# A change to a kernel

A Trainium2 kernel in raw Bass. Each change is traced through the code before it is run; then its result is given, and at the end why.

## The inputs

The reference program's inputs, by name, type and shape:

~~~text
x: float32 [2, 2048, 512]
ctx_2048: float32 [2, 77, 1024]
mask_BxS2_ik0: int32 [2, 77]
L0_attn_Wq: float32 [512, 512]
L0_attn_Wkv_short: float32 [512, 1024]
L0_attn_Wkv_long: float32 [512, 1024]
L0_attn_Wo: float32 [512, 512]
L0_attn_mix_weight: float32 []
L0_attn_decay_factor: float32 []
L0_xattn_b: float32 [1]
L0_ffn_w_gate: float32 [1408, 512]
L0_ffn_w_up: float32 [1408, 512]
L0_ffn_w_down: float32 [512, 1408]
~~~

## The kernel

This version passes the check below. Parts that the changes do not touch are left out, as marked.

~~~python
from contextlib import ExitStack
import concourse.bass as bass
from concourse import mybir
F32 = mybir.dt.float32
F16 = mybir.dt.float16
I32 = mybir.dt.int32
U32 = mybir.dt.uint32
ALU = mybir.AluOpType
ACT = mybir.ActivationFunctionType
AX = mybir.AxisListType
P = 128
B, L, H = 2, 2048, 512
NH, HD = 16, 32
KT = H // P
BANK = 512
EPS = 1e-5
class Rises:
    def __init__(self, sem, per_pass, step=1, credit=0):
        self.sem, self.per_pass, self.step, self.credit = sem, per_pass, step, credit
    def at(self, n, k):
        return n * (self.per_pass * self.step) + (self.credit * self.per_pass + k) * self.step
    def before(self, n, k):
        return self.at(n, k) - self.per_pass * self.step
def wait_apart(eng, rises, value, passed):
    eng.wait_ge(rises.sem, value)
    eng.sem_inc(passed, 1)
def give_credit(pool, counts):
    for s in counts:
        if s.credit:
            pool.sem_inc(s.sem, s.credit * s.per_pass * s.step)
# ... lines 31 to 36 left out
def f16_parts(x):
    dims = " ".join("abcde"[:len(x.shape) - 1])
    return x.bitcast(F16).rearrange(f"{dims} (s f) -> {dims} s f", s=2)
class Quantiser:
# ... lines 41 to 45 left out
    def __call__(self, n, src, dst, width, done):
# ... lines 47 to 50 left out
        wide = lambda ap: ap[:, 0:blocks].unsqueeze(2).to_broadcast([P, blocks, FP4])
        t, m = dst, m[:, 0:width]
        def link(ins):
            ins.then_inc(sig.sem, 1)
            self.k += 1
            dve.wait_ge(sig.sem, sig.at(n, self.k))
        link(nc.vector.tensor_reduce(amax[:, 0:blocks], by16(src), AX.X, ALU.max, apply_absolute_value=True))
        link(nc.vector.tensor_scalar(scale[:, 0:blocks], amax[:, 0:blocks], 1.0 / 6.0, 1e-12, ALU.mult, ALU.max))
        link(nc.vector.reciprocal(inv[:, 0:blocks], scale[:, 0:blocks]))
        link(nc.vector.scalar_tensor_tensor(by16(t), by16(src), SHADE, wide(inv), ALU.mult, ALU.mult))
        link(nc.vector.tensor_scalar(m.bitcast(U32), t.bitcast(U32), EXPONENT, None, ALU.bitwise_and))
        link(nc.vector.tensor_scalar(m, m, 1.0, ROUNDER, ALU.max, ALU.mult))
        link(nc.vector.tensor_tensor(t, t, m, ALU.add))
# ... lines 64 to 70 stand in the diff
        dist_i = sb("dist_int", [P, 2, P], I32)
# ... lines 72 to 80 stand in the diff
            sp.dma_start(gates[:, 0:1], mix_weight.to_broadcast([P, 1])).then_inc(gate_in, 16)
# ... lines 82 to 90 stand in the diff
            nc.gpsimd.iota(dist_i[:, 1, :], pattern=[[-1, P]], base=0, channel_multiplier=1).then_inc(counted, 1)
            nc.gpsimd.iota(pos_i[:, :], pattern=[[1, L // P]], base=0, channel_multiplier=L // P).then_inc(counted, 1)
        @block.scalar
        def _(act):
            act.wait_ge(gate_in, 32)
            nc.scalar.activation(gates[:, 2:3], gates[:, 0:1], ACT.Exp, scale=-1.0).then_inc(gate_exp, 1)
        @block.vector
        def _(dve):
            done = [0]
            def link(ins):
                ins.then_inc(linked, 1)
                done[0] += 1
                dve.wait_ge(linked, done[0])
            dve.wait_ge(gate_exp, 1)
            link(nc.vector.tensor_scalar_add(gates[:, 2:3], gates[:, 2:3], 1.0))
            link(nc.vector.reciprocal(gates[:, 3:4], gates[:, 2:3]))
            link(nc.vector.tensor_scalar(gates[:, 4:5], gates[:, 3:4], -1.0, 1.0, ALU.mult, ALU.add))
            link(nc.vector.tensor_scalar(gates[:, 5:6], gates[:, 1:2], -1.0, 1.0, ALU.mult, ALU.add))
            link(nc.vector.tensor_scalar(gates[:, 6:7], gates[:, 5:6], -2.0, None, ALU.mult))
            dve.wait_ge(counted, 3)
            link(nc.vector.tensor_copy(dist[:, :, :], dist_i[:, :, :]))
            link(nc.vector.tensor_scalar(dist[:, :, :], dist[:, :, :], 0.0, gates[:, 6:7], ALU.max, ALU.mult))
            link(nc.vector.tensor_copy(kinkA[:, :], dist[:, 0, :]))
            link(nc.vector.tensor_copy(kinkB[:, 0, :], dist[:, 1, :]))
            link(nc.vector.tensor_tensor(kinkB[:, 1, :], dist[:, 1, :], kinkB[:, 0, :], ALU.subtract))
            link(nc.vector.tensor_copy(pos[:, 0, :], pos_i[:, :]))
            link(nc.vector.tensor_scalar(pos[:, 0, :], pos[:, 0, :], gates[:, 5:6], None, ALU.mult))
            link(nc.vector.tensor_copy(pos16[:, 0, :], pos[:, 0, :]))
            link(nc.vector.tensor_tensor(pos[:, 1, :], pos[:, 0, :], pos16[:, 0, :], ALU.subtract))
            link(nc.vector.tensor_copy(pos16[:, 1, :], pos[:, 1, :]))
# ... lines 121 to 127 stand in the diff
QKT = 3 * H // P
VT = 2 * TG
JOBS = 3
EXTRA = FT - B * NG
DOWN_TILES = (6, FT - 6)
JOB_WIDE = max(H, max(DOWN_TILES) * P)
JOB_AT = ((0, 3, 6, 9, 12, 14), (0, 3, 7, 12, 14, 16), (0, 3, 7))
JOB_TURNED = ((4, 7, 10, 13, 16, 18), (5, 8, 11, 15, 17, 19), (5, 8, 11))
MEASURE, NORM = 5, 9
UPSCALE = 64.0
PRODUCTS = ((0, 0), (0, 1), (1, 0))
# ... lines 139 to 145 stand in the diff
        xT = sb("xn_T_parts", [P, 2, KT, 2, GROUP], F16)
        w_parts = sb("w_qkv_parts", [P, 2, KT, 5 * H], F16)
        parts = sb("qk_parts", [P, 4, 2, GROUP], F16)
        v_heads = sb("v_heads", [P, 2, NH, TG, HD], F32)
        raw = sb("w_raw", [P, 3, JOB_WIDE], F32)
        quant = sb("w_quant", [P, 3, JOB_WIDE], F32)
        down_T = sb("w_down_T", [P, 2, max(DOWN_TILES), P], F16)
        scratch = [sb("wq_amax", [P, JOB_WIDE // FP4], F32), sb("wq_scale", [P, JOB_WIDE // FP4], F32),
                   sb("wq_inv", [P, JOB_WIDE // FP4], F32), sb("wq_m", [P, JOB_WIDE], F32)]
        ident = sb("ident_p", [P, P], F32)
        stats = sb("stats_p", [P, TG, 6], F32)
        mv = sb("mean_var_p", [P, TG, 2], F32)
        std = sb("std_p", [P, TG], F32)
        rstd = sb("rstd_p", [P, TG], F32)
        eps = sb("eps_p", [P, 1], F32)
        tp = ps("transposed_p", [P, 2, BANK], F32)
# ... lines 162 to 167 stand in the diff
        stat = Rises(sem("p_stat"), TG)
        aggr = Rises(sem("p_aggr"), TG)
        rooted = Rises(sem("p_rooted"), 1)
        inverted = Rises(sem("p_inverted"), 1)
        normed = Rises(sem("p_normed"), TG)
        turned = Rises(sem("p_turned"), KT)
        copied = Rises(sem("p_copied"), KT, credit=1)
        copied_lo = Rises(sem("p_copied_lo"), KT, credit=1)
        w_hi = sem("p_weights_hi")
        w_lo = sem("p_weights_lo")
        product = Rises(sem("p_product"), QKT + VT, credit=1)
        hi_done = Rises(sem("p_hi"), QKT)
        lo_done = Rises(sem("p_lo"), QKT)
# ... lines 181 to 187 stand in the diff
        w_turned = Rises(sem("w_turned"), JOBS, credit=1)
        w_copied = Rises(sem("w_copied"), JOBS)
        w_copied_lo = Rises(sem("w_copied_lo"), JOBS)
        down_stored = Rises(sem("w_down_stored"), 2, 16, credit=1)
        block = ctx.enter_context(nc.Block())
        scale = float(HD) ** -0.5
        def is_last(n):
            return isinstance(n, int) and n == B * NG - 1
        def count_before(n):
            return EXTRA if is_last(n) else 0
        def jobs(n, u, left):
            first = u * DOWN_TILES[0]
            tiles = [(0, n, w_gate, 0, H), (1, n, w_up, 0, H), (2, n // 2, w_down, first, DOWN_TILES[u] * P)]
            if left < 2:
                tiles += [(u, B * NG + i, (w_gate, w_up)[u], 0, H) for i in range(EXTRA)]
            return tiles
        def turned_to(kind, row, width, part):
            if kind == 2:
                return down_T[:, part, 0:width // P, :]
            return f16_parts(wgu[:, :, :, :])[:, 0:KT, kind, part, bass.ds(row * P, P)]
        def over_groups(eng, group):
            with nc.Fori(0, B * NG // 2 - 1, engines=[eng.engine], hint_back_edge=True) as m:
                for u in range(2):
                    group(m * 2 + u, u, 2)
            for u in range(2):
                group(B * NG - 2 + u, u, 1 - u)
        def bank_free(eng, n, j):
            k = j - 4
            if k < 0:
                t, a = divmod(k + VT, 2)
                s = (vs_done, vl_done)[a]
                eng.wait_ge(s.sem, s.before(n, t + 1))
            elif k < QKT:
                eng.wait_ge(lo_done.sem, lo_done.at(n, k + 1))
            else:
                t, a = divmod(k - QKT, 2)
                s = (vs_done, vl_done)[a]
                eng.wait_ge(s.sem, s.at(n, t + 1))
        @block.sync
        def _(sp):
            def load_job(n, u, left, k):
                _, row, src, first, width = jobs(n, u, left)[k]
                if k >= 3 or not isinstance(n, int) or n > 0:
                    sp.wait_ge(quantised.sem, quantised.at(n, count_before(n) + k - 2))
                sp.dma_start(raw[:, k % 3, 0:width], src[bass.ds(row * P, P), first * P:first * P + width])\
                    .then_inc(raw_in[k % 3].sem, 16)
            def after_product(n, u, left, m):
                for k in range(len(jobs(n, u, left))):
                    if m == min(JOB_AT[left][k] + 2, QKT + VT - 1):
                        if k + 3 < len(jobs(n, u, left)):
                            load_job(n, u, left, k + 3)
                        elif left:
                            load_job(n + 1, 1 - u, 2, k % 3)
                    if k == 2 and m == JOB_TURNED[left][k] + 2:
                        sp.wait_ge(w_copied_lo.sem, w_copied_lo.at(n, count_before(n) + 3))
                        first, count = u * DOWN_TILES[0], DOWN_TILES[u]
                        for part in range(2):
                            sp.dma_start(f16_parts(wd_scr)[:, first:first + count, part, bass.ds(n // 2 * P, P)],
# ... lines 246 to 251 stand in the diff
                    sp.dma_start(xg[:, u, :, :], group_of(x, n + 2)).then_inc(loaded[u].sem, 16)
                for m in range(QKT):
                    sp.wait_ge(lo_done.sem, lo_done.at(n, m + 1))
                    sp.dma_start(qk_scr[m // KT, bass.ds(n // NG, 1), (m % KT) * P:(m % KT + 1) * P, :,
                                        bass.ds(n % NG, 1), :].rearrange("o p two u n -> (o p) (two u) n"),
                                 parts[:, m % 4, :, :]).then_inc(stored[m % 4].sem, 16)
                    after_product(n, u, left, m)
                for m in range(QKT, QKT + VT):
                    after_product(n, u, left, m)
                for a, done in ((0, vs_done), (1, vl_done)):
                    sp.wait_ge(done.sem, done.at(n, TG))
                    dst = v_scr[a, bass.ds(n // NG * NH, NH), :, bass.ds(n % NG * TG, TG), :]
# ... lines 264 to 270 stand in the diff
        def _(pool):
            give_credit(pool, [copied, copied_lo, product, vs_done, vl_done, w_turned, down_stored] + stored + v_stored)
            nc.gpsimd.memset(ident[:, :], 0.0).then_inc(ident0, 1)
            pool.wait_ge(ident0, 1)
            nc.gpsimd.affine_select(out=ident[:, :], in_=ident[:, :], compare_op=ALU.not_equal, fill=1.0, base=0,
                                    pattern=[[-1, P]], channel_multiplier=1).then_inc(consts, 1)
            nc.gpsimd.memset(eps[:, :], EPS).then_inc(consts, 1)
        @block.vector
        def _(dve):
            def measure(n, u):
                dve.wait_ge(loaded[u].sem, loaded[u].at(n // 2, 1))
                for t in range(TG):
# ... lines 283 to 303 left out
            def weight_jobs(n, u, left, m):
                for k, (kind, row, _, _, width) in enumerate(jobs(n, u, left)):
                    if m == JOB_TURNED[left][k]:
                        number = count_before(n) + k
                        wait_apart(dve, w_copied, w_copied.at(n, number + 1), passed)
                        nc.vector.scalar_tensor_tensor(
                            turned_to(kind, row, width, 1), wt[:, 0:width].rearrange("p (c q) -> p c q", q=P), UPSCALE,
                            turned_to(kind, row, width, 0), ALU.mult, ALU.subtract).then_inc(w_copied_lo.sem, 1)
                for k, (_, _, _, _, width) in enumerate(jobs(n, u, left)):
# ... lines 313 to 320 left out
            def group(n, u, left):
# ... lines 322 to 333 left out
                for t in range(TG):
                    j = QKT + 2 * t + 1
                    dve.wait_ge(product.sem, product.at(n, j + 1))
                    if t == 0:
                        dve.wait_ge(v_stored[1].sem, v_stored[1].before(n, 1))
# ... lines 339 to 353 left out
        def _(act):
# ... lines 355 to 361 left out
            def weight_jobs(n, u, left, m):
                for k, (kind, row, _, _, width) in enumerate(jobs(n, u, left)):
                    if m == JOB_TURNED[left][k]:
# ... lines 365 to 368 left out
                        nc.scalar.activation(turned_to(kind, row, width, 0), wt[:, 0:width].rearrange("p (c q) -> p c q", q=P),
                                             ACT.Copy, scale=UPSCALE).then_inc(w_copied.sem, 1)
            def group(n, u, left):
                for m in range(QKT):
# ... lines 373 to 375 left out
                    s = stored[m % 4]
# ... lines 377 to 382 left out
                for t in range(TG):
                    j = QKT + 2 * t
                    act.wait_ge(product.sem, product.at(n, j + 1))
                    if t == 0:
                        act.wait_ge(v_stored[0].sem, v_stored[0].before(n, 1))
# ... lines 388 to 397 left out
            act.wait_ge(consts, 2)
# ... lines 399 to 405 left out
        def _(pe):
            pe.wait_ge(consts, 2)
# ... lines 408 to 414 left out
            def weight_jobs(n, u, left, m):
                for k, (_, _, _, _, width) in enumerate(jobs(n, u, left)):
                    if m == JOB_TURNED[left][k]:
                        number = count_before(n) + k
                        pe.wait_ge(quantised.sem, quantised.at(n, number + 1))
                        if number or not isinstance(n, int) or n > 0:
# ... lines 421 to 454 left out
KB = L // P
NQ = L // BANK
CHUNKS = KB * NQ
UNITS = 4
PASSES = B * NH // 2
PBUF = 8
TURN = 7
PARTS3 = 3 * HD
NPOS = 6
MROW = PARTS3 + NPOS
# ... lines 465 to 467 left out
WEIGH = 10
MIX = 11
BY_POOL = (0, 1, 3, 5, 7, 9, 11, 13, 14)
BY_DMA = ((2, 6, 10), (4, 8, 12, 15))
ADDS = len(BY_POOL) - 1
POURS = [len(blocks) for blocks in BY_DMA]
COUNT_POURED = (14, KB + 3)
COUNT_ADDED = KB + 1
TAKE_SUMS = 5
def adds_until(kb):
    return max(1, BY_POOL.index(kb))
def chunks_of(i):
# ... lines 480 to 486 stand in the diff
        ps = lambda name, shape, dt: ctx.enter_context(nc.psum_tensor(name, shape, dt))
        sem = lambda name: ctx.enter_context(nc.semaphore(name))
        q_op = [sb(f"q_operand{w}", [P, L], F16) for w in range(UNITS)]
        q_up = [sb(f"q_operand_above{w}", [P, L], F16) if w % 2 == 0 else None for w in range(UNITS)]
        k_op = [sb(f"k_operand{w}", [P, L], F16) for w in range(UNITS)]
        v_op = sb("v_operand", [P, UNITS, KB, HD], F32)
        ones = sb("ones", [P, HD], F32)
        probs = sb("probs_T", [P, PBUF, L], F32)
        added_sum = sb("probs_added", [P, 2, L], F32)
        poured_sum = [sb(f"probs_poured{i}", [P, L], F32) for i in range(2)]
        rowmax = sb("rowmax_parts", [P, 2, KB, NQ], F32)
        negmax = sb("negmax", [P, 2, KB], F32)
        maxT = sb("negmax_T", [KB, 2, P], F16)
        oT = sb("o_T", [P, 2, BANK], F32)
        sums = sb("sums_T", [P, BANK], F32)
        inv = sb("sums_inverse", [P, BANK], F32)
        o_w = sb("o_weighed", [P, 2, BANK], F32)
        o_mix = sb("o_mixed", [P, 2, BANK], F32)
        ident = sb("ident_f32", [P, P], F32)
        ident16 = sb("ident_f16", [P, P], F16)
        pa = ps("scores_qk", [P, 3, BANK], F32)
        pb = ps("scores_kq", [P, 2, BANK], F32)
        po = ps("outputs_T", [P, BANK], F32)
        pc = ps("sums", [P, BANK], F32)
# ... lines 511 to 517 stand in the diff
        scoredA = Rises(sem("a_scored_qk"), UNITS * CHUNKS)
        maxed = Rises(sem("a_maxed"), UNITS * (CHUNKS + 1), credit=1)
        turned = Rises(sem("a_max_turned"), UNITS)
        roundm = Rises(sem("a_max_rounded"), UNITS)
        scoredB = Rises(sem("a_scored_kq"), UNITS * CHUNKS)
        expd = Rises(sem("a_exp"), UNITS * CHUNKS, credit=1)
        summed = Rises(sem("a_pv"), UNITS * KB, credit=1)
        added = Rises(sem("a_added"), UNITS * ADDS, credit=1)
        poured = [Rises(sem(f"a_poured{i}"), UNITS * POURS[i], 16) for i in range(2)]
        counted = Rises(sem("a_counted"), UNITS, credit=1)
        counted_poured = [Rises(sem(f"a_counted_poured{i}"), UNITS, credit=1) for i in range(2)]
        taken = Rises(sem("a_o_taken"), UNITS, credit=1)
        sums_out = Rises(sem("a_sums_out"), UNITS, credit=1)
        inverted = Rises(sem("a_inverted"), UNITS * NQ)
        weighed = Rises(sem("a_weighed"), UNITS, credit=1)
        mixed = Rises(sem("a_mixed"), 2)
        stored = [Rises(sem(f"a_stored{p}"), NQ, 16, credit=1) for p in range(2)]
        block = ctx.enter_context(nc.Block())
        def after(w, n, last, steps=1):
# ... lines 537 to 542 stand in the diff
                p, a = divmod(w, 2)
                head = n * 2 + p
                def scr(which, part):
                    return qk_scr[which, bass.ds(head // NH, 1), bass.ds(head % NH * HD, HD), part, :, :]\
                        .rearrange("o d u n -> (o d) (u n)")
                s = opened[w].sem
                for dst in (q_op[w], q_up[w]) if a == 0 else (q_op[w],):
                    for r, part in enumerate((0, 0, 1)):
                        sp.dma_start(dst[r * HD:(r + 1) * HD, :], scr(0, part)).then_inc(s, 16)
                for r, part in enumerate((0, 1, 0)):
# ... lines 553 to 558 stand in the diff
                sp.wait_ge(roundm.sem, roundm.at(n, w + 1))
                for dst in (q_op[w], q_up[w]) if w % 2 == 0 else (q_op[w],):
                    sp.dma_start(dst[MROW:MROW + 1, :], maxT[:, w % 2, :]).then_inc(maxrow[w].sem, 16)
            def store(p, n):
                sp.wait_ge(mixed.sem, mixed.at(n, p + 1))
                for qt in range(NQ):
                    dst = attn_scr[bass.ds(n * 2 + p, 1), :, qt * BANK:(qt + 1) * BANK]
# ... lines 566 to 584 stand in the diff
                    if after(w, n, last):
                        place_max(*after(w, n, last))
                    if w == 0 and not first:
                        store(1, n - 1)
                    if w == 2:
                        store(0, n)
                    if not last:
                        sp.wait_ge(scoredB.sem, scoredB.at(n, (w + 1) * CHUNKS))
                        load(w, n + 1)
            one_pass(0, True, False)
            with nc.Fori(0, (PASSES - 2) // TURN, engines=[sp.engine], hint_back_edge=True) as m:
                for i in range(TURN):
                    one_pass(m * TURN + (i + 1), False, False)
            one_pass(PASSES - 1, False, True)
            store(1, PASSES - 1)
            for s in stored:
                sp.wait_ge(s.sem, s.at(PASSES - 1, s.per_pass))
        @block.gpsimd
        def _(pool):
            give_credit(pool, [maxed, expd, summed, added, counted, taken, sums_out, weighed] + counted_poured + stored)
            nc.gpsimd.memset(ones[:, :], 1.0).then_inc(consts, 1)
            nc.gpsimd.memset(ident[:, :], 0.0).then_inc(chain, 1)
            pool.wait_ge(chain, 1)
            nc.gpsimd.affine_select(out=ident[:, :], in_=ident[:, :], compare_op=ALU.not_equal, fill=1.0, base=0,
# ... lines 609 to 614 stand in the diff
                if b == 1:
                    first = probs[:, 0, :]
                    wait_apart(pool, counted, counted.at(n, w - 1), passed)
                else:
                    first = total
                    wait_apart(pool, added, added.at(n, w * ADDS + adds_until(b) - 1), passed)
                nc.gpsimd.tensor_tensor(total, first, probs[:, b % PBUF, :], ALU.add).then_inc(added.sem, 1)
            def pour(w, n, b, c):
                i = BY_DMA[c].index(b)
                wait_apart(pool, expd, expd.at(n, (w * KB + b + 1) * NQ), passed)
                if i == 0:
                    wait_apart(pool, counted_poured[c], counted_poured[c].at(n, w), passed)
                    nc.gpsimd.dma_start(poured_sum[c][:, :], probs[:, b % PBUF, :]).then_inc(poured[c].sem, 16)
# ... lines 628 to 631 left out
            def one_pass(n):
                for w in range(UNITS):
# ... lines 634 to 639 left out
                for i in range(2):
                    one_pass(m * 2 + i)
        @block.scalar
        def _(act):
            def round_max(w, n):
                act.wait_ge(turned.sem, turned.at(n, w + 1))
                if w >= 2:
                    act.wait_ge(maxrow[w - 2].sem, maxrow[w - 2].at(n, maxrow[w - 2].per_pass))
                elif not isinstance(n, int) or n > 0:
                    s = maxrow[w + 2]
                    act.wait_ge(s.sem, s.before(n, s.per_pass))
                nc.scalar.copy(maxT[:, w % 2, :], pt[0:KB, 0:P]).then_inc(roundm.sem, 1)
            def take_sums(w, n):
# ... lines 653 to 658 stand in the diff
                    back = unit_before(w, n, first)
                    for kb in range(KB):
                        if back and kb == TAKE_SUMS:
                            take_sums(*back)
                        if kb == (TURN_MAX + 2) % KB and after(w, n, last):
                            round_max(*after(w, n, last))
                        u, b = divmod(w * KB + kb - PBUF, KB)
                        act.wait_ge(summed.sem, summed.at(n, u * KB + b + 1))
                        if b in BY_POOL:
                            act.wait_ge(added.sem, added.at(n, u * ADDS + adds_until(b)))
                        elif u >= 0 or not first:
                            c = int(b in BY_DMA[1])
                            act.wait_ge(poured[c].sem, poured[c].at(n, u * POURS[c] + BY_DMA[c].index(b) + 1))
                        for qt in range(NQ):
                            k = (w * KB + kb) * NQ + qt
                            act.wait_ge(scoredB.sem, scoredB.at(n, k + 1))
                            nc.scalar.activation(probs[:, kb % PBUF, qt * BANK:(qt + 1) * BANK], pb[:, k % 2, :], ACT.Exp)\
                                .then_inc(expd.sem, 1)
            one_pass(0, True, False)
            with nc.Fori(0, (PASSES - 2) // TURN, engines=[act.engine], hint_back_edge=True) as m:
                for i in range(TURN):
                    one_pass(m * TURN + (i + 1), False, False)
            one_pass(PASSES - 1, False, True)
# ... lines 682 to 690 stand in the diff
                nc.vector.reduce_max(rowmax[:, w % 2, c // NQ, c % NQ:c % NQ + 1], pa[:, k % 3, :], AX.X)\
                    .then_inc(maxed.sem, 1)
            def negate(w, n):
                dve.wait_ge(maxed.sem, maxed.at(n, (w + 1) * (CHUNKS + 1) - 1))
                nc.vector.tensor_reduce(negmax[:, w % 2, :], rowmax[:, w % 2, :, :], AX.X, ALU.max, negate=True)\
                    .then_inc(maxed.sem, 1)
            for c in range(CHUNKS):
                max_chunk(0, 0, c)
            negate(0, 0)
            for c in range(EARLY):
                max_chunk(1, 0, c)
            def take(w, n):
                dve.wait_ge(summed.sem, summed.at(n, (w + 1) * KB))
# ... lines 704 to 712 left out
            def mix(p, n):
                dve.wait_ge(weighed.sem, weighed.at(n, 2 * p + 2))
                dve.wait_ge(stored[p].sem, stored[p].before(n, NQ))
                nc.vector.tensor_tensor(o_mix[:, p, :], o_w[:, 0, :], o_w[:, 1, :], ALU.add).then_inc(mixed.sem, 1)
            def one_pass(n, first, last):
                for w in range(UNITS):
# ... lines 719 to 730 left out
                            if c == CHUNKS - 1:
                                negate(*unit)
                        if back and i == MIX and back[0] % 2:
                            mix(back[0] // 2, back[1])
            one_pass(0, True, False)
            with nc.Fori(0, (PASSES - 2) // TURN, engines=[dve.engine], hint_back_edge=True) as m:
                for i in range(TURN):
                    one_pass(m * TURN + (i + 1), False, False)
            one_pass(PASSES - 1, False, True)
            end = (UNITS - 1, PASSES - 1)
            for r in range(NQ):
                invert(*end, r)
            weigh(*end)
# ... lines 744 to 751 stand in the diff
                r = tile - chunk * NQ
                if r < 0:
                    return [(0, NQ, 1)]
                if r >= NQ:
                    return [(0, NQ, -1)]
                return [x for x in ((0, r, -1), (r, 1, 0), (r + 1, NQ - 1 - r, 1)) if x[1]]
            def scores_for_max(w, n, c):
                t, kc = divmod(c, NQ)
                k = w * CHUNKS + c
                if c == 0:
                    pe.wait_ge(opened[w].sem, opened[w].at(n, opened[w].per_pass))
                if k >= 3:
                    pe.wait_ge(maxed.sem, maxed.at(n, k - 2 + (k - 3) // CHUNKS))
                else:
                    m = max(j for j in range(UNITS * CHUNKS) if j % 3 == k)
                    pe.wait_ge(maxed.sem, maxed.before(n, m + 1 + m // CHUNKS))
                bank = pa[:, k % 3, :]
                if w % 2:
                    last = score(bank, q_op[w][0:PARTS3, t * P:(t + 1) * P],
                                 k_op[w][0:PARTS3, kc * BANK:(kc + 1) * BANK], True, True)
                else:
                    for i, (r, m, side) in enumerate(runs(t, kc)):
                        q = (q_up if side > 0 else q_op)[w]
                        out = bank[:, r * P:(r + m) * P]
                        last = score(out, q[0:MROW, t * P:(t + 1) * P],
                                     k_op[w][0:MROW, kc * BANK + r * P:kc * BANK + (r + m) * P], i == 0, side != 0)
# ... lines 778 to 780 left out
            def turn_max(w, n):
                pe.wait_ge(maxed.sem, maxed.at(n, (w + 1) * (CHUNKS + 1)))
                if w > 0 or not isinstance(n, int) or n > 0:
                    pe.wait_ge(roundm.sem, roundm.at(n, w))
                nc.tensor.transpose(pt[0:KB, 0:P], negmax[:, w % 2, :], ident[:, :]).then_inc(turned.sem, 1)
            def scores_for_exp(w, n, kb, qt):
# ... lines 787 to 790 left out
                k = k_op[w][0:MROW + 1, kb * P:(kb + 1) * P]
                bank = pb[:, number % 2, :]
                if w % 2:
                    last = score(bank, k, q_op[w][0:MROW + 1, qt * BANK:(qt + 1) * BANK], True, True)
                else:
                    for j, (r, m, side) in enumerate(runs(kb, qt)):
                        q = (q_up if side < 0 else q_op)[w]
                        out = bank[:, r * P:(r + m) * P]
                        last = score(out, k, q[0:MROW + 1, qt * BANK + r * P:qt * BANK + (r + m) * P], j == 0, side != 0)
                        if side == 0:
                            for part in range(2):
                                last = score(out, ident16[:, :], kinkB[:, part, :], False, part == 1)
# ... lines 803 to 811 left out
            def count(src, done, first, last):
                for qt in range(NQ):
                    mm = nc.tensor.matmul(pc[qt * HD:(qt + 1) * HD, :], ones[:, :], src[:, qt * BANK:(qt + 1) * BANK],
# ... lines 815 to 818 left out
                    pe.wait_ge(sums_out.sem, sums_out.at(n, w))
                pe.wait_ge(poured[c].sem, poured[c].at(n, (w + 1) * POURS[c]))
                count(poured_sum[c], counted_poured[c], c == 0, c == 1)
            def count_added(w, n):
                pe.wait_ge(added.sem, added.at(n, (w + 1) * ADDS))
                count(added_sum[:, w % 2, :], counted, False, False)
            def counts(w, n, i):
                for c in range(2):
                    if i == COUNT_POURED[c]:
                        count_poured(w, n, c)
                if i == COUNT_ADDED:
                    count_added(w, n)
# ... lines 831 to 836 stand in the diff
                    scores_for_exp(0, 0, *divmod(c - NQ, NQ))
            def one_pass(n, first, last):
                for w in range(UNITS):
                    ahead, back = after(w, n, last), unit_before(w, n, first)
                    def scores(kb, qt):
                        if kb < KB:
                            scores_for_exp(w, n, kb, qt)
                        elif ahead:
                            scores_for_exp(*ahead, kb - KB, qt)
                    for i in range(KB):
                        distance, chunks = chunks_of(i)
                        unit = after(w, n, last, distance)
# ... lines 849 to 870 left out
            end = (UNITS - 1, PASSES - 1)
# ... lines 872 to 880 left out
NT = B * L // P
# ... lines 882 to 902 left out
class Turns:
    def __init__(self, sem, order, kind):
        self.sem, self.values = sem, {}
# ... lines 906 to 909 left out
    def passed(self, eng, k, n):
        if n >= 0:
            eng.wait_ge(self.sem, self.values[k, n])
class Mark:
    def __init__(self, sem, per_tile=1, step=1):
        self.sem, self.per_tile, self.step = sem, per_tile, step
    def passed(self, eng, n, k=None):
        if n >= 0:
            eng.wait_ge(self.sem, (n * self.per_tile + (self.per_tile if k is None else k)) * self.step)
# ... lines 919 to 923 left out
def finish(nc, x, attn_scr, wo, ctx_in, mask, bias, wgu, wd_scr, out):
    with ExitStack() as ctx:
        sb = lambda name, shape, dt: ctx.enter_context(nc.sbuf_tensor(name, shape, dt))
        ps = lambda name, shape, dt: ctx.enter_context(nc.psum_tensor(name, shape, dt))
        sem = lambda name: ctx.enter_context(nc.semaphore(name))
        wo_sb = sb("wo_sb", [P, KT, H], F32)
        wd = sb("w_down", [P, FT, 2, H], F16)
        ident = sb("identity", [P, P], F32)
        ident16 = sb("identity_f16", [P, P], F16)
        ctx_sb = sb("ctx_sb", [CTX, B, CD], F32)
        kx = sb("kx", [P, B, XH // 2, PAIR], F32)
        mask_i = sb("mask_int", [P, B, CTX], I32)
        mask_f = sb("mask_f", [P, B, CTX], F32)
        bias_f = sb("bias_f", [P, 1], F32)
        mask_x = sb("mask_x", [P, B, XH, CTX], F32)
# ... lines 939 to 962 left out
        x16 = sb("x_parts", [P, 2, H], F16)
        xqT = sb("xq_T", [P, 2, KT, 2, P], F16)
# ... lines 965 to 967 left out
        h16 = sb("hidden_parts", [P, 2, FF], F16)
        hT = sb("hidden_T", [P, FT, 2, P], F16)
# ... lines 970 to 976 left out
        ph = ps("f_hidden_T", [P, 4, 2, P], F16)
        px = ps("f_x_T", [P, KT, 2, P], F16)
# ... lines 979 to 1004 left out
        block = ctx.enter_context(nc.Block())
        @block.sync
        def _(sp):
            sp.dma_start(wo_sb[:, :, :], wo.rearrange("(c p) n -> p c n", p=P)).then_inc(weights, 16)
            sp.dma_start(ctx_sb[:, :, :], ctx_in.rearrange("b s d -> s b d")).then_inc(weights, 16)
            sp.dma_start(mask_i[:, :, :].rearrange("p b s -> p (b s)"),
                         mask.rearrange("(o b) s -> o (b s)", o=1).to_broadcast([P, B * CTX])).then_inc(weights, 16)
            sp.dma_start(bias_f[:, :], bias.rearrange("(o b) -> o b", o=1).to_broadcast([P, 1])).then_inc(weights, 16)
# ... lines 1013 to 1032 left out
        def _(pool):
# ... lines 1034 to 1042 left out
            wide = lambda ap: ap.unsqueeze(2).to_broadcast([P, H // FP4, FP4])
# ... lines 1044 to 1075 left out
        def _(act):
            act.wait_ge(ready, 3)
            for b in range(B):
# ... lines 1079 to 1088 left out
            def normalise(n, i, src):
                shifted[i].passed(act, n)
                nc.scalar.activation(ln[i][:, :], src, ACT.Identity, bias=shift[i][:, 0:1], scale=rstd[i][:, 0:1])\
                    .then_inc(normed[i].sem, 1)
            def slot(kind, n):
# ... lines 1094 to 1117 left out
                elif kind == "copy probs":
                    x_product.passed(act, n - 1)
                    for i, src in enumerate((pt[0:CTX, :], pl[0:CTX, 1, :])):
                        p_turned.passed(act, n, i + 1)
                        nc.scalar.copy(pT[:, i * 4:(i + 1) * 4, :], src.rearrange("p (c q) -> p c q", q=P))\
# ... lines 1123 to 1152 left out
        def _(dve):
            def link(ins, k):
                ins.then_inc(mask_link, 1)
                dve.wait_ge(mask_link, k)
            dve.wait_ge(weights, 64)
            link(nc.vector.tensor_copy(mask_f[:, :, :], mask_i[:, :, :]), 1)
            link(nc.vector.tensor_scalar(mask_f[:, :, :], mask_f[:, :, :], -1.0, 1.0, ALU.mult, ALU.add), 2)
            link(nc.vector.tensor_scalar(mask_f[:, :, :], mask_f[:, :, :], MASKED, bias_f[:, 0:1], ALU.mult, ALU.add), 3)
            for b in range(B):
                link(nc.vector.tensor_copy(mask_x[:, b, :, :], mask_f[:, b, :].unsqueeze(1).to_broadcast([P, XH, CTX])), 4 + b)
            quant_h = [Quantiser(nc, dve, links[i], scratch) for i in range(2)]
            def measure(n, i, src):
                nc.vector.bn_stats(stats[i][:, :], src).then_inc(stat[i].sem, 1)
# ... lines 1166 to 1174 left out
            def slot(kind, n):
# ... lines 1176 to 1183 left out
                elif kind == "softmax":
# ... lines 1185 to 1194 left out
                    nc.vector.tensor_tensor(lg[:, :, :], lg[:, :, :], lmax[:, :].unsqueeze(2).to_broadcast([P, XH, CTX]),
# ... lines 1196 to 1201 left out
                elif kind == "scale cross":
# ... lines 1203 to 1205 left out
                    nc.vector.tensor_tensor(xo[:, :].rearrange("p (h d) -> p h d", d=XD),
                                            pl[:, 0, :].rearrange("p (h d) -> p h d", d=XD),
                                            linv[:, :].unsqueeze(2).to_broadcast([P, XH, XD]), ALU.mult)\
# ... lines 1209 to 1253 left out
        def _(pe):
            pe.wait_ge(weights, 64)
            pe.wait_ge(ready, 3)
            for b in range(B):
# ... lines 1258 to 1262 left out
            def slot(kind, n):
# ... lines 1264 to 1283 left out
                elif kind == "turn probs":
                    exped.passed(pe, n)
                    q_copied.passed(pe, n)
                    for i, dst in enumerate((pt[0:CTX, :], pl[0:CTX, 1, :])):
                        for j in range(4):
                            last = nc.tensor.transpose(dst[:, j * P:(j + 1) * P], lg[:, i * 4 + j, :], ident[:, :])
# ... lines 1290 to 1296 left out
                elif kind == "turn x":
                    x_lo.passed(pe, n)
                    xq_copied.passed(pe, n - 1)
                    for c in range(KT):
                        for part in range(2):
                            last = nc.tensor.transpose(px[:, c, part, :], x16[:, part, c * P:(c + 1) * P], ident16[:, :])
                    last.then_inc(xq_turned.sem, 1)
                elif kind[:7] == "turn h ":
# ... lines 1305 to 1311 left out
                    for j in range(m):
                        for part in range(2):
                            last = nc.tensor.transpose(ph[:, j, part, :], h16[:, part, (c + j) * P:(c + j + 1) * P], ident16[:, :])
# ... lines 1315 to 1346 left out
def kernel(**inputs):
# ... lines 1348 to 1358 left out
    out = nc.dram_tensor("out", (B * L // P, P, H), F32, kind="ExternalOutput").ap()
    qk_scr = nc.dram_tensor("qk_parts_dram", (3, B, H, 2, NG, GROUP), F16, kind="Internal").ap()
    pos_scr = nc.dram_tensor("positions_dram", (8, L), F16, kind="Internal").ap()
    attn_scr = nc.dram_tensor("attention_dram", (B, H, L), F32, kind="Internal").ap()
    x = aps["x"]
    v_scr = nc.dram_tensor("v_dram", (2, B * NH, P, KB, HD), F32, kind="Internal").ap()
# ... lines 1365 to 1367 left out
    with (nc.sbuf_tensor("w_gate_up", [P, KT, 2, FF], F32) as wgu, nc.sbuf_tensor("gates", [P, 8], F32) as gates,
          nc.sbuf_tensor("kink_qk", [P, P], F16) as kinkA, nc.sbuf_tensor("kink_kq", [P, 2, P], F16) as kinkB):
        with ExitStack() as ctx:
            w = ctx.enter_context(nc.sbuf_tensor("w_qkv", [P, KT, 5 * H], F32))
            xg = ctx.enter_context(nc.sbuf_tensor("x_groups", [P, 2, TG, H], F32))
            weights = [ctx.enter_context(nc.semaphore(f"p_weights{i}")) for i in range(5)]
            x_in = [ctx.enter_context(nc.semaphore(f"p_loaded{u}")) for u in range(2)]
            sources = ((aps["L0_attn_Wq"], 0), (wkv_s, 0), (wkv_l, 0), (wkv_s, H), (wkv_l, H))
            loads = [(w[:, :, i * H:(i + 1) * H], src[:, c0:c0 + H].rearrange("(c p) n -> p c n", p=P), weights[i])
                     for i, (src, c0) in enumerate(sources)]
            groups = [(xg[:, u, :, :], group_of(x_groups, u), x_in[u]) for u in range(2)]
            prepare(nc, aps["L0_attn_mix_weight"], aps["L0_attn_decay_factor"], gates, kinkA, kinkB, pos_scr,
# ... lines 1380 to 1382 left out
        attend(nc, qk_scr, v_scr, gates, kinkA, kinkB, pos_scr, attn_scr.rearrange("b (h d) n -> (b h) d n", d=HD))
# ... lines 1384 to 1386 left out
    return r.results[0]["out"].reshape(B, L, H)
~~~

## The check

Each version is built for the chip and then run in the instruction-level simulator with its race detector on. The run must end, and the outputs must be finite and agree with the reference within bounds. A version can fail by a data race, a semaphore race, a deadlock, NaN or inf, wrong values, a read of memory that it has not written, or a refusal by the build. The simulator fills memory that was never written with NaN and refuses most reads of bytes that still belong to an earlier tile.

## Change 1, to the kernel above

~~~diff
--- before.py
+++ after.py
@@ -64,7 +64,11 @@
         link(nc.vector.tensor_tensor(t, t, m, ALU.subtract))
         last = nc.vector.tensor_tensor(by16(dst), by16(t), wide(scale), ALU.mult)
         last.then_inc(done.sem, 1)
+PENDING = {}
 def prepare(nc, mix_weight, decay_factor, gates, kinkA, kinkB, pos_scr, first_loads):
+    kept = ExitStack()
+    pos16 = kept.enter_context(nc.sbuf_tensor("pos_parts", [P, 8, L // P], F16))
+    PENDING["positions"] = kept, pos16, pos_scr
     with ExitStack() as ctx:
         sb = lambda name, shape, dt: ctx.enter_context(nc.sbuf_tensor(name, shape, dt))
         sem = lambda name: ctx.enter_context(nc.semaphore(name))
@@ -72,9 +76,8 @@
         dist = sb("dist", [P, 2, P], F32)
         pos_i = sb("pos_int", [P, L // P], I32)
         pos = sb("pos", [P, 2, L // P], F32)
-        pos16 = sb("pos_parts", [P, 8, L // P], F16)
         gate_in, gate_exp, counted = sem("c_gate_in"), sem("c_gate_exp"), sem("c_counted")
-        linked, parts_done, stored = sem("c_linked"), sem("c_parts_done"), sem("c_stored")
+        linked = sem("c_linked")
         block = ctx.enter_context(nc.Block())
         @block.sync
         def _(sp):
@@ -82,9 +85,6 @@
             sp.dma_start(gates[:, 1:2], decay_factor.to_broadcast([P, 1])).then_inc(gate_in, 16)
             for dst, src, done in first_loads:
                 sp.dma_start(dst, src).then_inc(done, 16)
-            sp.wait_ge(parts_done, 1)
-            sp.dma_start(pos_scr.rearrange("r (p i) -> p r i", p=P), pos16[:, :, :]).then_inc(stored, 16)
-            sp.wait_ge(stored, 16)
         @block.gpsimd
         def _(pool):
             nc.gpsimd.iota(dist_i[:, 0, :], pattern=[[1, P]], base=0, channel_multiplier=-1).then_inc(counted, 1)
@@ -121,7 +121,7 @@
             link(nc.vector.tensor_tensor(pos16[:, 2, :], pos[:, 1, :], pos16[:, 1, :], ALU.subtract))
             link(nc.vector.tensor_scalar(pos16[:, 3:6, :], pos16[:, 0:3, :], -1.0, None, ALU.mult))
             link(nc.vector.memset(pos16[:, 6, :], 1.0))
-            nc.vector.memset(pos16[:, 7, :], -1.0).then_inc(parts_done, 1)
+            link(nc.vector.memset(pos16[:, 7, :], -1.0))
 GROUP = 512
 NG = L // GROUP
 TG = GROUP // P
@@ -139,7 +139,8 @@
 def group_of(x, n):
     return x[bass.ds(n, 1), :, :].rearrange("o (t p) d -> p (o t) d", p=P)
 def project(nc, x, w, weights, xg, x_in, qk_scr, v_scr, w_gate, w_up, w_down, wgu, wd_scr):
-    with ExitStack() as ctx:
+    kept, pos16, pos_scr = PENDING["positions"]
+    with kept, ExitStack() as ctx:
         sb = lambda name, shape, dt: ctx.enter_context(nc.sbuf_tensor(name, shape, dt))
         ps = lambda name, shape, dt: ctx.enter_context(nc.psum_tensor(name, shape, dt))
         sem = lambda name: ctx.enter_context(nc.semaphore(name))
@@ -162,6 +163,7 @@
         mm = ps("products_p", [P, 4, BANK], F32)
         wt = ps("w_turned_p", [P, 2 * BANK], F32)
         consts = sem("p_consts")
+        pos_stored = sem("p_positions_stored")
         ident0 = sem("p_ident0")
         passed = sem("p_passed")
         loaded = [Rises(s, 1, 16) for s in x_in]
@@ -181,7 +183,8 @@
         vs_done = Rises(sem("p_vs"), TG, credit=1)
         vl_done = Rises(sem("p_vl"), TG, credit=1)
         stored = [Rises(sem(f"p_stored{i}"), QKT // 4, 16, credit=1) for i in range(4)]
-        v_stored = [Rises(sem(f"p_v_stored{i}"), 1, 16, credit=1) for i in range(2)]
+        v_stored = [Rises(nc.alloc_semaphore(f"p_v_stored{i}"), 1, 16, credit=1) for i in range(2)]
+        PENDING["v stored"] = v_stored
         raw_in = [Rises(sem(f"w_loaded{i}"), 1, 16) for i in range(3)]
         links = Rises(sem("w_linked"), JOBS * (Quantiser.steps - 1))
         quantised = Rises(sem("w_quantised"), JOBS)
@@ -246,6 +249,7 @@
                                          down_T[:, part, 0:count, :]).then_inc(down_stored.sem, 16)
             for k in range(3):
                 load_job(0, 0, 2, k)
+            sp.dma_start(pos_scr.rearrange("r (p i) -> p r i", p=P), pos16[:, :, :]).then_inc(pos_stored, 16)
             def group(n, u, left):
                 if left > 1:
                     sp.wait_ge(turned.sem, turned.at(n, KT))
@@ -264,7 +268,8 @@
                     sp.dma_start(dst.rearrange("h p k d -> p h (k d)"),
                                  v_heads[:, a, :, :, :].rearrange("p h k d -> p h (k d)")).then_inc(v_stored[a].sem, 16)
             over_groups(sp, group)
-            for s in stored + v_stored:
+            sp.wait_ge(pos_stored, 16)
+            for s in stored:
                 sp.wait_ge(s.sem, s.at(B * NG - 1, s.per_pass))
             sp.wait_ge(down_stored.sem, down_stored.at(B * NG - 1, 2))
         @block.gpsimd
@@ -480,7 +485,6 @@
     k = (i - ASTEPS) % KB * NQ
     return (1 if i < ASTEPS else 2), list(range(k, k + NQ))
 EARLY = (KB - ASTEPS) * NQ
-ROW_LOADS = UNITS + 6 * UNITS // 2
 def attend(nc, qk_scr, v_scr, gates, kinkA, kinkB, pos_scr, attn_scr):
     with ExitStack() as ctx:
         sb = lambda name, shape, dt: ctx.enter_context(nc.sbuf_tensor(name, shape, dt))
@@ -511,7 +515,9 @@
         pt = ps("turned", [P, BANK], F32)
         consts = sem("a_consts")
         chain = sem("a_const_chain")
-        rows = sem("a_rows")
+        rows = [sem(f"a_rows{i}") for i in range(2)]
+        zeroed = sem("a_zeroed")
+        v_written = PENDING["v stored"]
         passed = sem("a_passed")
         opened = [Rises(sem(f"a_opened{w}"), 10 - 3 * (w % 2), 16) for w in range(UNITS)]
         maxrow = [Rises(sem(f"a_maxrow{w}"), 2 - w % 2, 16) for w in range(UNITS)]
@@ -537,6 +543,16 @@
             return (w + steps, n) if w + steps < UNITS else None if last else (w + steps - UNITS, n + 1)
         def unit_before(w, n, first):
             return (w - 1, n) if w > 0 else None if first else (UNITS - 1, n - 1)
+        def load_positions(eng, w):
+            one, minus_one = (pos_scr[r:r + 1, :].to_broadcast([3, L]) for r in (6, 7))
+            for dst, src in ((k_op[w], (one, pos_scr[0:3, :], pos_scr[6:7, :])), (q_op[w], (pos_scr[3:6, :], one)),
+                             (q_up[w], (pos_scr[0:3, :], minus_one))):
+                for third, part in enumerate(src):
+                    row = PARTS3 + 3 * third
+                    eng.dma_start(dst[row:min(row + 3, MROW + third // 2), :], part).then_inc(rows[w // 2], 16)
+        def v_was_written(eng):
+            for s in v_written:
+                eng.wait_ge(s.sem, s.at(B * NG - 1, 1))
         @block.sync
         def _(sp):
             def load(w, n):
@@ -553,6 +569,8 @@
                     sp.dma_start(k_op[w][r * HD:(r + 1) * HD, :], scr(1 + a, part)).then_inc(s, 16)
                 if not isinstance(n, int) or n > 0:
                     sp.wait_ge(summed.sem, summed.before(n, (w + 1) * KB))
+                if w == 0 and isinstance(n, int) and n == 0:
+                    v_was_written(sp)
                 sp.dma_start(v_op[:, w, :, :], v_scr[a, bass.ds(head, 1), :, :, :].rearrange("o p k d -> p (o k) d"))\
                     .then_inc(s, 16)
             def place_max(w, n):
@@ -566,19 +584,13 @@
                     sp.dma_start(dst.rearrange("o d q -> (o d) q"), o_mix[qt * HD:(qt + 1) * HD, p, :])\
                         .then_inc(stored[p].sem, 16)
             load(0, 0)
-            for w in (0, 2):
-                one, minus_one = (pos_scr[r:r + 1, :].to_broadcast([3, L]) for r in (6, 7))
-                for dst, src in ((k_op[w], (one, pos_scr[0:3, :], pos_scr[6:7, :])), (q_op[w], (pos_scr[3:6, :], one)),
-                                 (q_up[w], (pos_scr[0:3, :], minus_one))):
-                    for third, part in enumerate(src):
-                        row = PARTS3 + 3 * third
-                        sp.dma_start(dst[row:min(row + 3, MROW + third // 2), :], part).then_inc(rows, 16)
-            sp.wait_ge(consts, 4)
+            load_positions(sp, 2)
+            sp.wait_ge(zeroed, 2)
             for w in (1, 3):
-                sp.dma_start(k_op[w][MROW:MROW + 1, :], pos_scr[6:7, :]).then_inc(rows, 16)
+                sp.dma_start(k_op[w][MROW:MROW + 1, :], pos_scr[6:7, :]).then_inc(rows[1], 16)
             for w in range(1, UNITS):
                 load(w, 0)
-            sp.wait_ge(rows, 16 * ROW_LOADS)
+            sp.wait_ge(rows[1], 16 * (7 + 2))
             place_max(0, 0)
             def one_pass(n, first, last):
                 for w in range(UNITS):
@@ -609,6 +621,10 @@
                                     pattern=[[-1, P]], channel_multiplier=1).then_inc(chain, 1)
             pool.wait_ge(chain, 2)
             nc.gpsimd.tensor_copy(ident16[:, :], ident[:, :]).then_inc(consts, 1)
+            for w in (1, 3):
+                nc.gpsimd.memset(q_op[w][PARTS3:P, :], 0.0)
+                nc.gpsimd.memset(k_op[w][PARTS3:P, :], 0.0).then_inc(zeroed, 1)
+            v_was_written(pool)
             def add(w, n, b):
                 total = added_sum[:, w % 2, :]
                 wait_apart(pool, expd, expd.at(n, (w * KB + b + 1) * NQ), passed)
@@ -653,6 +669,7 @@
                 act.wait_ge(counted_poured[1].sem, counted_poured[1].at(n, w + 1))
                 act.wait_ge(weighed.sem, weighed.at(n, w))
                 nc.scalar.copy(sums[:, :], pc[:, :]).then_inc(sums_out.sem, 1)
+            load_positions(act, 0)
             round_max(0, 0)
             def one_pass(n, first, last):
                 for w in range(UNITS):
@@ -682,9 +699,6 @@
             take_sums(UNITS - 1, PASSES - 1)
         @block.vector
         def _(dve):
-            for w in (1, 3):
-                nc.vector.memset(q_op[w][PARTS3:P, :], 0.0)
-                nc.vector.memset(k_op[w][PARTS3:P, :], 0.0).then_inc(consts, 1)
             def max_chunk(w, n, c):
                 k = w * CHUNKS + c
                 dve.wait_ge(scoredA.sem, scoredA.at(n, k + 1))
@@ -744,8 +758,8 @@
             mix(1, PASSES - 1)
         @block.tensor
         def _(pe):
-            pe.wait_ge(consts, 4)
-            pe.wait_ge(rows, 16 * ROW_LOADS)
+            pe.wait_ge(consts, 2)
+            pe.wait_ge(rows[0], 16 * 7)
             def score(out, lhsT, rhs, start, stop):
                 return nc.tensor.matmul(out, lhsT, rhs, start=start, stop=stop, skip_group_check=True)
             def runs(tile, chunk):
@@ -831,6 +845,7 @@
             for c in range(CHUNKS):
                 scores_for_max(0, 0, c)
             turn_max(0, 0)
+            pe.wait_ge(rows[1], 16 * (7 + 2))
             for c in range(EARLY):
                 scores_for_max(1, 0, c)
                 if NQ <= c < NQ + 6:
~~~

### Trace

1. Hunks in order.
- `prepare`: `pos16` moves to an outer `kept` stack; `parts_done`, `stored`, the SP wait and the `pos_scr` store go; the last memset becomes a `link`.
- `project`: `with kept, ExitStack()`; new `pos_stored`; `v_stored` taken by `nc.alloc_semaphore`, so it outlives `project`; the `pos_scr` store is issued after the first three `load_job` calls; SP's tail waits on `pos_stored` and no longer on `v_stored`.
- `attend`: `ROW_LOADS` goes; `rows` becomes two semaphores; new `zeroed`, `v_written`, `load_positions`, `v_was_written`.
- SP `load`: `v_was_written(sp)` before the first `v_op` load; SP loads positions for unit 2 only, waits `zeroed` 2, then `rows[1]` 144.
- Pool: four memsets on `q_op`/`k_op` of units 1 and 3, partitions 96 to 127, moved from DVE; then `v_was_written(pool)`.
- ACT: `load_positions(act, 0)` onto `rows[0]`.
- PE: `consts` 2, `rows[0]` 112, later `rows[1]` 144.

2. `pos16` lifetime. It is allocated before the inner tensors of `prepare` and freed after those of `project`, so the nesting is last-in first-out. Its size is 8·16·2 = 256 bytes per partition. DVE ends `prepare` with a wait on its last write through `link`. The SP store in `project` has no wait of its own on that write and relies on the block boundary, whose mechanism is not printed. The `first_loads` semaphores are allocated in `kernel`, outside both. SP waits `pos_stored` 16 before `project` ends, which closes the later reads of `pos_scr` up to that same boundary.

3. Count of position loads. Per unit: three DMAs into `k_op` (rows 96:99, 99:102, and for third 2, `min(105, 102+1)` gives 102:103), two into `q_op`, two into `q_up`: 7. The old constant is 4 + 6·4//2 = 16 = 2·7 + 2, which agrees. `rows[0]` reaches 112 from ACT's seven DMAs. `rows[1]` reaches 16·9 = 144 from SP's seven plus two. Each wait is for the full total, so no partial count can meet it. ACT may issue plain DMAs, and `q_up[0]`, `q_up[2]` exist since both units are even.

4. `consts` in `attend`. Pool's `ones` memset and `ident16` copy give 2, and the two DVE increments have left with the memsets. PE's wait on 2 covers `ones`, `ident16`, and `ident` through `chain` 2. Whether any omitted line waits on `consts` 4 is not shown; the printed waits all match.

5. Row `MROW` = 102 of `q_op[0]` and `q_up[0]`. SP's `place_max(0, 0)` writes 102:103 and no longer waits directly for unit 0's position loads. Those loads write rows 96:99 and 99:102 of the q operands, so the rows are disjoint. `scores_for_max(0, ...)` reads `0:MROW` after `rows[0]` 112 and `opened[0]`. `scores_for_exp(0, ...)` reads `k_op[0]` row 102, written by ACT's third DMA and covered by the same wait. ACT's DMAs and the q and k loads of SP's `load(0, 0)` (rows 0 to 95) touch different partitions.

6. Pool memsets. They are SBUF writes starting at partition 96, 32 partitions, legal for GpSimd. SP waits `zeroed` 2, then writes row 102 of `k_op[1]` and `k_op[3]`; both increments sit on exactly those memsets, so that overwrite is ordered. The `q_op` memsets carry no increment. Is `q_op[3]` done when `zeroed` is 2? The Trainium skill, GPSIMD Engine Reference, says each core serves its own 16 partitions, starts the next instruction once its share of the previous one is finished, and an instruction completes only when all eight cores have. Both memsets of a unit cover the same partitions, hence the same cores 6 and 7, so the cross-core warning of that page does not bite. Readers follow: PE waits `rows[1]` 144, which includes the two DMAs issued after `zeroed` 2, before any unit 1 work; `place_max` for units 1 and 3 follows on SP. No cycle arises: the memsets come before any Pool wait on other engines except `v_was_written`, which follows them.

7. `v_scr` read after write. `v_stored` has per_pass 1, step 16, credit 1: `at(7, 1)` = 7·16 + (1+1)·16 = 144, which is the credit 16 plus eight stores. SP waits both semaphores before the first `v_op` load at w = 0, n = 0; `load(1..3, 0)` and all later loads follow on SP. The DRAM read is ordered and the value is reachable.

8. What else did the removed tail wait protect? The last trip, n = 7, issues two stores reading `v_heads[:, a, ...]` and SP then waits only `pos_stored`, `stored`, `down_stored`. The Trainium skill, DMA: Bandwidth & Descriptors, states that completion is not FIFO per issuing engine and that only a DMA's full increment says it has landed. All of those other DMAs were issued before the v stores: `after_product` for `down_T` at m ≤ 19 precedes them. ACT and DVE waits in `project` use `before(n, 1)`, at n = 7 the value 128, which covers seven stores. So `project` ends with two DMAs still possibly reading `v_heads`, and its SBUF is freed.

9. Who writes those bytes next? Offsets from the stack base after `gates` and kinks, assuming stack allocation. In `project`: `w` 4·2560·4 = 40960, `xg` 2·4·512·4 = 16384, `pos16` 256, one omitted line of allocation, `xT` 16384, `w_parts` 40960, `parts` 8192. That puts `v_heads` at 123136 or later, 2·16·4·32·4 = 16384 long. In `attend`, after `w` and `xg` are released: ten operands of 4096 = 40960, `v_op` 8192 to 49152, `ones` 128, `probs` 65536 from 49280 to 114816, `added_sum` 16384 to 131200, `poured_sum` 16384 to 147584, then `rowmax`, `negmax`, `maxT` about 1.1 KiB, `oT` and the rest.

10. Early unguarded writers. SP's first nine DMAs, ACT's position loads and the Pool memsets all land below 40960, on the old `w`, clear of `v_heads`. With no omitted tensor, `v_heads` spans 123136 to 139520: `added_sum` and `poured_sum`, written by Pool instructions and Pool DMAs after `v_was_written(pool)`. With an omitted 8192-byte normalised group it spans 131328 to 147712, whose last 128 bytes reach `rowmax` at 147584; that size is not shown. `rowmax` is written by DVE after `scoredA`, after PE's wait on `opened[0]`, whose full count of 160 includes the `v_op` load issued after `v_was_written(sp)`. Every PE, ACT and DVE compute write descends from that wait. The unguarded `ones` sits at 49152; `ident` and `ident16` sit last, near 165000, beyond either span. The suspicion closes on these two waits, subject to the unseen allocation.

11. Semaphore reuse. `v_stored` is not released, so late increments land on no semaphore of `attend`. How the block end treats outstanding DMAs and live semaphore values is not printed, and the Trainium skill does not say.

12. Weighing. Counts agree, no wait is unreachable, and no read precedes its writer. The riskiest new access is the in-flight read of `v_heads` across the boundary against `attend`'s writes; `v_was_written(sp)` ahead of the `opened[0]` load and `v_was_written(pool)` close it. A residual race from the address layout remains possible. The forecast is a pass.

Verdict before the run: it passes the check (chance of passing: 66 in 100).

### Result

The version failed with a data race.

~~~text
RaceCondition: Serialization hazard (Pool instruction with Q7 core 6 writing SBUF partitions 96-111 then Pool instruction with Q7 core 0 writing SBUF partitions 96-111): the earlier instruction is Pool instruction #16 and engine Pool is only synchronized with Pool instructions through #15 when the current instruction issues; two Q7 cores both reading, or both writing, the same 16 SBUF partitions at the same time can corrupt data and hang the Pool engine (seen on trn2 hardware). Make the Pool engine wait for the earlier instruction's completion before it issues the current one.
Earlier instruction:
I-5159 :  PL TensorCopy wait:S[a_const_chain]>=2 out=[dt.float16@ident_f16_set:[[128, 128], [1, 128]]] in=[dt.float32@ident_f32_set:[[128, 128], [1, 128]]]  update:S[a_consts]++1
Current instruction:
I-5160 :  PL Memset out=[dt.float16@q_operand1_set+196608:[[2048, 32], [1, 2048]]] mode=Const constant=0 
~~~

## Trying a fix

Core 6 belongs to `I-5159`, the `ident16` copy starting at partition 0; core 0 belongs to `I-5160`, the added `q_op[1]` memset. Cores are counted from an operand's start partition, so a memset of `[PARTS3:P]` gives partitions 96-111 to core 0. The copy is Pool #16. `pool.wait_ge(chain, 2)` stands before it, so nothing covers it when the memset issues. Moving the memsets to Pool set this off; step 6 compared only memset with memset. The reverse slip follows: the first `add` starts at partition 0 again, with no direct wait on the memsets. A repair needs Pool waits at both changes of mapping: `consts` 2 before, all four memsets on `zeroed` after. The four share one mapping and need none between.

~~~diff
--- before.py
+++ after.py
@@ -586,5 +586,5 @@
             load(0, 0)
             load_positions(sp, 2)
-            sp.wait_ge(zeroed, 2)
+            sp.wait_ge(zeroed, 4)
             for w in (1, 3):
                 sp.dma_start(k_op[w][MROW:MROW + 1, :], pos_scr[6:7, :]).then_inc(rows[1], 16)
@@ -622,7 +622,9 @@
             pool.wait_ge(chain, 2)
             nc.gpsimd.tensor_copy(ident16[:, :], ident[:, :]).then_inc(consts, 1)
+            pool.wait_ge(consts, 2)
             for w in (1, 3):
-                nc.gpsimd.memset(q_op[w][PARTS3:P, :], 0.0)
+                nc.gpsimd.memset(q_op[w][PARTS3:P, :], 0.0).then_inc(zeroed, 1)
                 nc.gpsimd.memset(k_op[w][PARTS3:P, :], 0.0).then_inc(zeroed, 1)
+            pool.wait_ge(zeroed, 4)
             v_was_written(pool)
             def add(w, n, b):
~~~

`consts` reaches 2 from the `ones` memset and the `ident16` copy, both earlier on Pool, so the copy has completed before core 0 touches partitions 96-111. Four memsets raise `zeroed` to 4, which Pool and SP both await in full; neither wait can deadlock. No space is added. The remaining risk is a second fault behind this one, chiefly the late `v_heads` reads across the block boundary, whose layout rests partly on left-out lines. A pass is likelier than not. Chance of passing: 79 in 100.

The patched version passed the check.

The `consts` wait removes the reported fault; the run had both new Pool waits and does not test them apart. The final `zeroed` wait in Pool is more order than needed. "The reverse slip follows" and "A repair needs Pool waits at both changes of mapping" are false: `add` waits on `expd`, which follows PE's `rows[1]` 144 and SP's `zeroed` wait. The remark on left-out lines goes too far: the allocations in `project` up to `v_heads` and those in `attend` are printed, and only the call of `project` is not. Pool's setup no longer overlaps the copy with the memsets.

## Why change 1 failed

The rule is the message's own: two Q7 cores must not both read, or both write, the same 16 SBUF partitions at once, even in different tensors. Before the change the memsets ran on DVE, and the printed Pool instructions around the copy all start at partition 0, so each core kept its partitions. The passing run has no wait between the memsets, which share one mapping. The message reports corruption and hangs on trn2 hardware; no chip run is shown.

The trace in hindsight. Step 6 went wrong: "Both memsets of a unit cover the same partitions, hence the same cores 6 and 7, so the cross-core warning of that page does not bite." It assumed that the core follows the absolute partition, and no step set the first memset against its Pool neighbour.

Steps 9 and 10 suppose "one omitted line of allocation". The diff prints all seven lines before `xT`, none of them a tensor allocation. Under the stack assumption `v_heads` spans 123136 to 139520, so the `rowmax` case does not arise. The other counts hold (112, 144, 160). The `v_heads` risk of step 12 was no fault to the simulator: the patched version keeps those lines.

To carry over. When an instruction is moved onto GpSimd, compare its start partition with those of the Pool compute instructions before and after it, even if the tensors differ. If two of them both read, or both write, the same partitions from different start partitions, check that Pool issues the later one only after an explicit drain or a wait that follows the earlier one's completion, directly or through other engines.
